# A change to a kernel

A Trainium2 kernel in Tile. Each change is traced through the code before it is run; then its result is given, and at the end why.

## The reference

~~~python
import numpy as np
import jax
import jax.numpy as jnp
def _softmax(x, axis=-1):
    return jax.nn.softmax(x, axis=axis)
def _gelu(x):
    return jax.nn.gelu(x, approximate=True)
def _silu(x):
    return jax.nn.silu(x)
def _sigmoid(x):
    return jax.nn.sigmoid(x)
def _layernorm(x, axis=-1, eps=1e-5):
    m = jnp.mean(x, axis=axis, keepdims=True)
    v = jnp.var(x, axis=axis, keepdims=True)
    return (x - m) / jnp.sqrt(v + eps)
def _scatter_add(tgt, idx, src, axis=0):
    return tgt.at[idx].add(src)
def _segment_sum(src, seg, n):
    return jax.ops.segment_sum(src, seg, n)
kernel_name = 'mk_rec_standalone_d1_rec_d1349f'
def setup_inputs(seed: int = 0):
    np.random.seed(seed)
    _w = jnp.asarray
    def _rec_inputs():
        import jax
        import jax.numpy as jnp
        _rk = jax.random.key(seed)
        r_inputs = 7.22013e-05 + 1.00017 * jax.random.normal(jax.random.fold_in(_rk, 1), (1024, 32, 128), jnp.float32)
        return r_inputs
    r_inputs = _rec_inputs()
    def _L0_rec_setup():
        import jax, jax.numpy as jnp
        import numpy as np
        import itertools
        FIELD_SIZE = 32
        EMBED_SIZE = 128
        _pairs = np.array(list(itertools.combinations(range(FIELD_SIZE), 2)), dtype=np.int32)
        I_IDX = jnp.asarray(_pairs[:, 0])
        J_IDX = jnp.asarray(_pairs[:, 1])
        key = jax.random.key(seed)
        k1, k2 = jax.random.split(key)
        B = 2048
        P = FIELD_SIZE * (FIELD_SIZE - 1) // 2
        inputs = jax.random.normal(k1, (B, FIELD_SIZE, EMBED_SIZE), dtype=jnp.float32)
        W = jax.random.normal(k2, (P, EMBED_SIZE, EMBED_SIZE), dtype=jnp.float32) * (1.0 / np.sqrt(EMBED_SIZE))
        return {'inputs': inputs, 'W': W}
    _L0_rec_all = _L0_rec_setup()
    _L0_rec_in = {k: v for k, v in _L0_rec_all.items() if k in ('W', )}
    del _L0_rec_all
    return {
        "r_inputs": r_inputs,
        "L0_rec_W": _L0_rec_in["W"],
    }
def reference(r_inputs, L0_rec_W):
    import jax
    import jax.numpy as jnp
    def _L0_rec_ref(inputs, W):
        import jax, jax.numpy as jnp
        import numpy as np
        import itertools
        FIELD_SIZE = 32
        EMBED_SIZE = 128
        _pairs = np.array(list(itertools.combinations(range(FIELD_SIZE), 2)), dtype=np.int32)
        I_IDX = jnp.asarray(_pairs[:, 0])
        J_IDX = jnp.asarray(_pairs[:, 1])
        v_i = inputs[:, I_IDX, :]
        v_j = inputs[:, J_IDX, :]
        transformed = jnp.einsum('bpd,ped->bpe', v_i, W)
        return transformed * v_j
    y = _L0_rec_ref(r_inputs, L0_rec_W)
    return y
~~~

## The kernel

This version passes the check below.

~~~python
from contextlib import ExitStack
import concourse.bass as bass
import concourse.tile as tile
from concourse import mybir
from concourse._compat import with_exitstack
F32 = mybir.dt.float32
F32R = mybir.dt.float32r
ALU = mybir.AluOpType
P = 128
NF = 32
NQ = NF * (NF - 1) // 2
BT = 1024
HB = 512
WC = 4
EPS = 2.0**-12
NATIVE = 5
LAG = 3
def _pairs():
    return [(i, j) for i in range(NF - 2, -1, -1) for j in range(i + 1, NF)]
@with_exitstack
def kernel_body(
    ctx: ExitStack,
    tc: tile.TileContext,
    xt: bass.AP,
    wt: bass.AP,
    out: bass.AP,
):
    nc = tc.nc
    pairs = _pairs()
    nchunk = NQ // WC
    xpool = ctx.enter_context(tc.tile_pool(name="x", bufs=1))
    spool = ctx.enter_context(tc.tile_pool(name="xs", bufs=2))
    rpool = ctx.enter_context(tc.tile_pool(name="wr", bufs=4))
    wpool = ctx.enter_context(tc.tile_pool(name="ws", bufs=3))
    tpool = ctx.enter_context(tc.tile_pool(name="tmp", bufs=2))
    opool = ctx.enter_context(tc.tile_pool(name="o", bufs=6))
    ppool = ctx.enter_context(tc.tile_pool(name="ps", bufs=8, space=bass.MemoryType.PSUM))
    x_sb = {}
    def load_x(f, pieces=1, eng=None):
        x_sb[f] = xpool.tile([P, BT], F32, tag=f"x{f}", name=f"x_{f}")
        s = BT // pieces
        for k in range(pieces):
            (eng or nc.sync).dma_start(out=x_sb[f][:, k * s : (k + 1) * s], in_=xt[:, f, k * s : (k + 1) * s])
    w_raw = {}
    def load_w(c, splits=(0, WC)):
        w_raw[c] = rpool.tile([P, WC, P], F32, tag="w", name=f"w_{c}")
        for a, b in zip(splits, splits[1:]):
            nc.sync.dma_start(out=w_raw[c][:, a:b, :], in_=wt[:, c * WC + a : c * WC + b, :])
    w_s = {}
    def split_w(c):
        raw = w_raw[c].rearrange("p q e -> p (q e)")
        h, l, d = [wpool.tile([P, WC * P], F32R, tag=t, name=f"{t}_{c}") for t in ("wh", "wl", "wd")]
        hs = tpool.tile([P, WC * P], F32, tag="t", name=f"whs_{c}")
        nc.scalar.mul(h, raw, 1.0 - 2.0**-13)
        nc.gpsimd.tensor_tensor(l, raw, h.bitcast(F32), ALU.subtract)
        nc.gpsimd.tensor_scalar(hs, h.bitcast(F32), EPS, 1.0, ALU.mult, ALU.mult)
        nc.gpsimd.tensor_tensor(d, l.bitcast(F32), hs, ALU.subtract)
        w_s[c] = (h, l, d)
    x_s = {}
    def split_x(f):
        h, l, d = [spool.tile([P, BT], F32R, tag=t, name=f"{t}_{f}") for t in ("xh", "xl", "xd")]
        for a in range(0, BT, HB):
            s = slice(a, a + HB)
            ls = tpool.tile([P, HB], F32, tag="t", name=f"xls_{f}_{a}")
            nc.scalar.mul(h[:, s], x_sb[f][:, s], 1.0 - 2.0**-13)
            nc.gpsimd.tensor_tensor(ls, x_sb[f][:, s], h[:, s].bitcast(F32), ALU.subtract)
            nc.gpsimd.tensor_scalar(l[:, s], ls, 1.0 / EPS, 1.0, ALU.mult, ALU.mult)
            nc.gpsimd.tensor_tensor(d[:, s], h[:, s].bitcast(F32), l[:, s].bitcast(F32), ALU.subtract)
        x_s[f] = (h, l, d)
    nq0 = NATIVE * (NATIVE + 1) // 2
    c0 = nq0 // WC
    load_w(0, (0, 1, WC))
    load_x(NF - 2, 2, nc.scalar)
    load_x(NF - 1, 2, nc.scalar)
    load_x(NF - 3)
    load_w(1)
    for f in (NF - 4, NF - 5):
        load_x(f)
    load_w(2)
    po, ots = {}, {}
    ctx.enter_context(tc.manual_schedule())
    def first(u):
        q, h = divmod(u, 2)
        i, c = pairs[q][0], q // WC
        r = slice(q % WC * P, (q % WC + 1) * P)
        s = slice(h * HB, (h + 1) * HB)
        po[u] = ppool.tile([P, HB], F32, tag="po", name=f"po_{u}")
        if q < nq0:
            nc.tensor.matmul(po[u], w_raw[c][:, q % WC, :], x_sb[i][:, s], start=True, stop=True)
        else:
            for t in (0, 1):
                nc.tensor.matmul(po[u], w_s[c][t][:, r], x_s[i][t][:, s], start=t == 0, stop=t == 1)
            nc.scalar.mul(po[u], po[u], 1.0 + EPS)
    def second(u):
        q, h = divmod(u, 2)
        i, j = pairs[q]
        r = slice(q % WC * P, (q % WC + 1) * P)
        s = slice(h * HB, (h + 1) * HB)
        if q >= nq0:
            nc.tensor.matmul(
                po[u], w_s[q // WC][2][:, r], x_s[i][2][:, s], start=False, stop=True, skip_group_check=True
            )
        if h == 0:
            ots[q] = opool.tile([P, BT], F32, tag="ot", name=f"ot_{q}")
        nc.vector.tensor_tensor(ots[q][:, s], po.pop(u), x_sb[j][:, s], ALU.mult)
        if q >= NQ - 2:
            nc.sync.dma_start(out=out[q, :, s], in_=ots[q][:, s])
        elif h == 1:
            nc.sync.dma_start(out=out[q], in_=ots[q])
    for u in range(2 * NQ + LAG):
        if u < 2 * NQ:
            q = u // 2
            i, j = pairs[q]
            c = q // WC
            if u % (2 * WC) == 0:
                if c + 3 < nchunk:
                    load_w(c + 3)
                for k in [c + 2] if c > 0 else [0, 1, 2]:
                    if c0 <= k < nchunk:
                        split_w(k)
            if u % 2 == 0 and j == i + 1:
                f = i - 4 if i < NF - 2 else NF - 6
                if f >= 0:
                    load_x(f)
                if 0 <= i - 1 < NF - 1 - NATIVE:
                    split_x(i - 1)
            first(u)
        if u >= LAG:
            second(u - LAG)
def kernel(**inputs):
    import numpy as _np
    import concourse.bacc as _bacc
    from concourse.bass_utils import run_bass_kernel_spmd as _run
    perm = _np.array([i * (2 * NF - 1 - i) // 2 + j - i - 1 for i, j in _pairs()])
    x = _np.asarray(inputs["r_inputs"])
    w = _np.asarray(inputs["L0_rec_W"])
    xt = _np.ascontiguousarray(x.transpose(2, 1, 0))
    wt = _np.ascontiguousarray(w[perm].transpose(2, 0, 1))
    nc = _bacc.Bacc("TRN2", target_bir_lowering=False, num_devices=1)
    arrays, args = {}, []
    for name, a in (("xt", xt), ("wt", wt)):
        arrays[f"in_{name}_dram"] = a
        args.append(nc.dram_tensor(f"in_{name}_dram", a.shape, mybir.dt.from_np(a.dtype), kind="ExternalInput").ap())
    args.append(nc.dram_tensor("out_0_dram", (NQ, P, BT), F32, kind="ExternalOutput").ap())
    with tile.TileContext(nc) as tc:
        kernel_body(tc, *args)
    r = _run(nc, [arrays], core_ids=[0])
    got = r.results[0]["out_0_dram"]
    y = _np.empty((BT, NQ, P), _np.float32)
    y[:, perm, :] = got.transpose(2, 0, 1)
    return y
~~~

## The check

Each version is built for the chip and then run in the instruction-level simulator with its race detector on. The run must end, and the outputs must be finite and agree with the reference within bounds. A version can fail by a data race, a semaphore race, a deadlock, NaN or inf, wrong values, a read of memory that it has not written, or a refusal by the build. The simulator fills memory that was never written with NaN and refuses most reads of bytes that still belong to an earlier tile. Tile gives a tile its slot at its first write; tiles of one tag take their slots in the order in which the code first writes them, while other ready work may be reordered; a deadlock over slots is found when the kernel is built.

## Change 1, to the kernel above

~~~diff
--- before.py
+++ after.py
@@ -15,6 +15,8 @@
 EPS = 2.0**-12
 NATIVE = 5
 LAG = 3
+WLEAD = 4
+XLEAD = 3
 def _pairs():
     return [(i, j) for i in range(NF - 2, -1, -1) for j in range(i + 1, NF)]
 @with_exitstack
@@ -30,10 +32,10 @@
     nchunk = NQ // WC
     xpool = ctx.enter_context(tc.tile_pool(name="x", bufs=1))
     spool = ctx.enter_context(tc.tile_pool(name="xs", bufs=2))
-    rpool = ctx.enter_context(tc.tile_pool(name="wr", bufs=4))
+    rpool = ctx.enter_context(tc.tile_pool(name="wr", bufs=5))
     wpool = ctx.enter_context(tc.tile_pool(name="ws", bufs=3))
     tpool = ctx.enter_context(tc.tile_pool(name="tmp", bufs=2))
-    opool = ctx.enter_context(tc.tile_pool(name="o", bufs=6))
+    opool = ctx.enter_context(tc.tile_pool(name="o", bufs=5))
     ppool = ctx.enter_context(tc.tile_pool(name="ps", bufs=8, space=bass.MemoryType.PSUM))
     x_sb = {}
     def load_x(f, pieces=1, eng=None):
@@ -57,28 +59,37 @@
         nc.gpsimd.tensor_tensor(d, l.bitcast(F32), hs, ALU.subtract)
         w_s[c] = (h, l, d)
     x_s = {}
-    def split_x(f):
-        h, l, d = [spool.tile([P, BT], F32R, tag=t, name=f"{t}_{f}") for t in ("xh", "xl", "xd")]
-        for a in range(0, BT, HB):
-            s = slice(a, a + HB)
-            ls = tpool.tile([P, HB], F32, tag="t", name=f"xls_{f}_{a}")
-            nc.scalar.mul(h[:, s], x_sb[f][:, s], 1.0 - 2.0**-13)
-            nc.gpsimd.tensor_tensor(ls, x_sb[f][:, s], h[:, s].bitcast(F32), ALU.subtract)
-            nc.gpsimd.tensor_scalar(l[:, s], ls, 1.0 / EPS, 1.0, ALU.mult, ALU.mult)
-            nc.gpsimd.tensor_tensor(d[:, s], h[:, s].bitcast(F32), l[:, s].bitcast(F32), ALU.subtract)
-        x_s[f] = (h, l, d)
+    def split_x(f, a):
+        if a == 0:
+            x_s[f] = [spool.tile([P, BT], F32R, tag=t, name=f"{t}_{f}") for t in ("xh", "xl", "xd")]
+        s = slice(a, a + HB)
+        h, l, d = [t[:, s] for t in x_s[f]]
+        ls = tpool.tile([P, HB], F32, tag="t", name=f"xls_{f}_{a}")
+        nc.scalar.mul(h, x_sb[f][:, s], 1.0 - 2.0**-13)
+        nc.gpsimd.tensor_tensor(ls, x_sb[f][:, s], h.bitcast(F32), ALU.subtract)
+        nc.gpsimd.tensor_scalar(l, ls, 1.0 / EPS, 1.0, ALU.mult, ALU.mult)
+        nc.gpsimd.tensor_tensor(d, h.bitcast(F32), l.bitcast(F32), ALU.subtract)
     nq0 = NATIVE * (NATIVE + 1) // 2
     c0 = nq0 // WC
+    first_q = {i: q for q, (i, j) in reversed(list(enumerate(pairs)))}
+    todo = []
+    for c in range(c0, nchunk):
+        todo.append(((c - 2) * WC, max(c * WC, nq0), lambda c=c: split_w(c)))
+    for i in range(NF - 2 - NATIVE, -1, -1):
+        for a in range(0, BT, HB):
+            todo.append((first_q.get(i + 2, nq0) if i < NF - 3 - NATIVE else 2, first_q[i], lambda i=i, a=a: split_x(i, a)))
+    todo.sort(key=lambda t: t[1])
     load_w(0, (0, 1, WC))
     load_x(NF - 2, 2, nc.scalar)
     load_x(NF - 1, 2, nc.scalar)
     load_x(NF - 3)
     load_w(1)
-    for f in (NF - 4, NF - 5):
+    for f in range(NF - 4, NF - 4 - XLEAD, -1):
         load_x(f)
-    load_w(2)
+    for c in range(2, WLEAD):
+        load_w(c)
+    ctx.enter_context(tc.manual_schedule())
     po, ots = {}, {}
-    ctx.enter_context(tc.manual_schedule())
     def first(u):
         q, h = divmod(u, 2)
         i, c = pairs[q][0], q // WC
@@ -108,25 +119,22 @@
         elif h == 1:
             nc.sync.dma_start(out=out[q], in_=ots[q])
     for u in range(2 * NQ + LAG):
+        q = u // 2
+        if u % (2 * WC) == 0 and q // WC + WLEAD < nchunk:
+            load_w(q // WC + WLEAD)
         if u < 2 * NQ:
-            q = u // 2
             i, j = pairs[q]
-            c = q // WC
-            if u % (2 * WC) == 0:
-                if c + 3 < nchunk:
-                    load_w(c + 3)
-                for k in [c + 2] if c > 0 else [0, 1, 2]:
-                    if c0 <= k < nchunk:
-                        split_w(k)
-            if u % 2 == 0 and j == i + 1:
-                f = i - 4 if i < NF - 2 else NF - 6
-                if f >= 0:
-                    load_x(f)
-                if 0 <= i - 1 < NF - 1 - NATIVE:
-                    split_x(i - 1)
+            if u % 2 == 0 and j == i + 1 and 0 <= i - 2 - XLEAD:
+                load_x(i - 2 - XLEAD)
             first(u)
         if u >= LAG:
             second(u - LAG)
+        if u % 2 == 1:
+            ready = [t for t in todo if t[0] <= q]
+            if ready:
+                ready[0][2]()
+                todo.remove(ready[0])
+    assert not todo
 def kernel(**inputs):
     import numpy as _np
     import concourse.bacc as _bacc
~~~

### Trace

1. Hunks in order.
 - Constants `WLEAD = 4` and `XLEAD = 3` are added.
 - Pool `wr` goes from 4 to 5 buffers and pool `o` from 6 to 5.
 - `split_x` now handles one half per call. Tags `xh`, `xl`, `xd` still have `bufs=2`, and tag `t` of `tmp` also has 2.
 - A sorted list `todo` of (ready, deadline, action) holds all `split_w` and `split_x` calls.
 - Preloads become x 28, 27, 26 and w 0 to 3. `manual_schedule()` moves one line up.
 - The main loop loads w at chunk c+4 and x at i-5, and after each odd `u` it issues one ready item.

2. Space, since the total is near the limit, in bytes per partition.
 - x: 32 × 4096 = 131072. xs: 3 × 2 × 4096 = 24576. wr: 5 × 2048 = 10240.
 - ws: 3 × 3 × 2048 = 18432. tmp: 2 × 2048 = 4096. o: 5 × 4096 = 20480.
 - The sum is 208896. The Trainium skill, on the SBUF page, gives about 208 KiB usable, or 212992, so it fits. The passing code summed to 210944.

3. Indices. `pairs` starts at i=30 with one pair, so row i has 31-i pairs. First pairs: i=30 at 0, 29 at 1, 28 at 3, 27 at 6, 26 at 10, 25 at 15, 24 at 21, 23 at 28. `first_q` is built over the reversed enumeration, so the smallest q is stored last and wins: it holds the start of each row. `nq0` = 15, `c0` = 3, `nchunk` = 124.

4. Does every x tile exist before its reads? Preloads cover 30, 31, 29, 28, 27, 26. In the loop `load_x(i - 2 - XLEAD)` loads 25 at i=30 (q=0), 24 at q=1, 23 at q=3, and finally 0 at i=5. `split_x(25)` is earliest at q=2, after its load. All 32 fields have a writer before use.

5. Raw weights with five slots. Chunks 0 to 3 are preloaded and `load_w(4)` comes at u=0, filling five slots. `load_w(5)` at u=8 takes the slot of chunk 0, whose matmuls are u=0 to 7, all written earlier. `load_w(8)` at u=32 can take that of chunk 3, read by native matmuls u=24 to 29 and by `split_w(3)`; if that split is written by then, no cycle arises. At the tail, u=992 gives q=496, and 124+4 is not below 124, so nothing is loaded out of range.

6. The `todo` list, sorted by deadline with stable ties, begins: c=3 (ready 4, due 15), x25 two halves (ready 2, due 15), c=4 (8, 16), c=5 (12, 20), x24 two halves (ready 2, due 21), c=6 (16, 24), c=7 (20, 28), x23 two halves (due 28). The ready value of x23 comes from `first_q.get(i + 2, nq0) if i < NF - 3 - NATIVE`: 23 < 24, so it is `first_q[25]` = 15.

7. Running the picks by hand, one per q.
 - q=2: x25 first half. q=3: x25 second half. q=4: c=3. q=5 and q=6: x24 halves.
 - q=7: none. q=8: c=4. q=12: c=5. q=13 and 14: none.
 - q=15, u=31: c=6 needs 16 and c=7 needs 20, so the first ready item is x23, half 0.
 Thus `split_w(3)` is written at q=4, which settles step 5. `w_s[3]` and `x_s[25]` both exist before q=15, so no lookup fails there.

8. Which slot does x23 receive? Tag `xh` has two buffers, filled by x25 and x24. The third tile takes x25's slot at `nc.scalar.mul(h, x_sb[f][:, s], 1.0 - 2.0**-13)`. Is x25 finished at u=31? Row 25 spans q=15 to 20, so u=30 to 41. Its `xh` tile is read by `nc.tensor.matmul(po[u], w_s[c][t][:, r], x_s[i][t][:, s], ...)` in `first(30)` through `first(41)`. At u=31 only `first(30)` and `first(31)` have been written. Ten more calls that read the tile come later in program order.

9. Does waiting for later instructions resolve by itself? Under `manual_schedule()` each engine keeps the written order.
 - ScalarE: the x23 `h` multiply sits before `nc.scalar.mul(po[u], po[u], 1.0 + EPS)` of `first(32)`. The skill's TensorE page calls ScalarE's queue strict FIFO, so the scaling of po_32 cannot pass the blocked multiply.
 - TensorE: loop u=35 writes `first(35)` and then `second(32)`, whose matmul with `start=False` accumulates onto the scaled po_32, so it must wait for that scaling. `first(36)` to `first(41)` are written after it, and matmuls run in program order.
 - Release of x25's `xh` needs `first(41)`.
 The loop closes: the x23 multiply waits on `first(41)`, which is behind `second(32)`, which waits on the po_32 scaling, which is behind the x23 multiply.

10. Contrast with the earlier placement, to test the reasoning. There `split_x(23)` was written at the start of row 24, u=42. All `first` reads of x25's `xh` and `xl` were already written. Only `second(39)` to `second(41)` still had to read `xd`, and `xd` is written by GpSimd, with the po scalings of those u already ahead on ScalarE. That wait had a way to finish; the new one, six pairs earlier, does not. The right start is that of row i+1, while the code takes that of row i+2.

11. Remaining places.
 - `split_w(6)` falls at q=16 and needs chunk 3's `wh` slot, last read by `first(31)`, already written; its `wd` waits on `second(31)`, written at loop u=34, with po_31 scaled earlier. It adds no cycle of its own.
 - `o` with five buffers: each output tile is freed by its own DMA, written before five more tiles begin.
 - 121 + 52 = 173 items fit in 496 picks, so the closing `assert not todo` should hold.

12. Weighing. The slot cycle on tag `xh` follows from fixed engine orders, so it holds on every schedule and needs no timing. Nothing found is met sooner. Tile orders reuse with waits, so a race or a stale read would not come first. The forecast is a deadlock over slots, found as the kernel is built, at x23's first write.

Verdict before the run: it deadlocks (chance of passing: 3 in 100).

### Result

The version deadlocked.

~~~text
DeadlockException: Deadlock detected!
Tile xh_23_297 (needed by I-301, InstActivation from kernel.py::68) is waiting for a slot of tag 'xh' of pool 'xs' (bufs=2); all of that tag's slots are held by xh_24_174, xh_25_125.
If the tiles on a line above must be live at the same time, raise bufs= for their tag or give some of them another tag.
  line 153, in kernel: with tile.TileContext(nc) as tc:
~~~

## Trying a fix

Steps 8 and 9 found this fault: `xh_23_297` is the x23 tile, `xh_25_125` and `xh_24_174` hold both slots of `xh`, and I-301, an activation, is its first write. The repair is the ready value that step 10 names, the start of row i+1.

~~~diff
--- before.py
+++ after.py
@@ -78,5 +78,5 @@
     for i in range(NF - 2 - NATIVE, -1, -1):
         for a in range(0, BT, HB):
-            todo.append((first_q.get(i + 2, nq0) if i < NF - 3 - NATIVE else 2, first_q[i], lambda i=i, a=a: split_x(i, a)))
+            todo.append((first_q[i + 1] if i < NF - 3 - NATIVE else 2, first_q[i], lambda i=i, a=a: split_x(i, a)))
     todo.sort(key=lambda t: t[1])
     load_w(0, (0, 1, WC))
~~~

The x23 halves move to q=21 and q=22, before row 23 starts at 28. By u=43 every `first` read of x25 is written; only `second(41)` still reads `xd`, its scaling lies ahead on ScalarE, and GpSimd alone waits. The window is narrower, but holds at least seven picks for two halves and a few weight splits, so deadlines should hold. Buffers and space stay unchanged. A second hidden fault remains possible, yet seems unlikely. Chance of passing: 90 in 100.

The patched version passed the check.

The run confirms the cause: with only the ready value moved to the start of row i+1, the version passes, though it was not run on a chip. The patch cures the fault rather than quieting the check. For fields 23 to 0 it gives up one row of head start in the x splits, whose earliest place is again the start of row i+1, as before the change; the halved `split_x`, the list and the deeper loads stay. `split_w` needed no edit. The buffer counts were not tested one by one.

## Why change 1 failed

The rule comes from the code and the message: with two slots and a fixed order, a third tile must not be first written while both slots are held by tiles with readers that cannot finish until that write has. Before the change, `split_x(i - 1)` at the start of row i kept to this rule: the `first` readers of the oldest `xh` and `xl` were already written, and the remaining `second` readers of the oldest `xd` had their scalings ahead on ScalarE.

On a chip. The build stops while the instructions are being ordered, so no program exists and nothing reaches a chip.

The trace in hindsight. Steps 8 and 9 decided it.

One count is false. Step 11 says "173 items fit in 496 picks"; the loop runs 2 × 496 + 3 = 995 trips, so odd u from 1 to 993 gives 497 picks. The 173 is right (121 + 52), and the conclusion stands.

The passing run also bears out step 11 on `split_w(6)`: the patched version still picks it at q = 16, where its `wd` waits on `second(31)`, written one trip later, and no deadlock follows.

To carry over. When splitting or hoisting work that first writes a tile of a tag whose slots are reused under a manual order, find the tile whose slot it takes and check that the old tile's readers are written before it, or can at least finish without anything queued behind the new write.
